# A change to a kernel

A Trainium2 kernel in raw Bass. Each change is traced through the code before it is run; then its result is given, and at the end why.

## The inputs

From the reference program:

~~~python
kernel_name = 'mk_early_fusion_d1_tok_img1024_r4_171921'
~~~

The reference program's inputs, by name, type and shape:

~~~text
x: float32 [16, 3, 112, 112]
txt: float32 [16, 77, 256]
L0_tok_W: float32 [256, 768]
L0_tok_b: float32 [256]
L0_attn_W_attn: float32 [3072, 256]
L0_attn_b_attn: float32 [3072]
L0_attn_W_proj: float32 [256, 1024]
L0_attn_b_proj: float32 [256]
L0_ffn_in_proj_w: float32 [4, 768, 256]
L0_ffn_in_proj_b: float32 [4, 768]
L0_ffn_out_proj_w: float32 [4, 256, 256]
L0_ffn_out_proj_b: float32 [4, 256]
L0_ffn_ln1_w: float32 [4, 256]
L0_ffn_ln1_b: float32 [4, 256]
L0_ffn_lin1_w: float32 [4, 1024, 256]
L0_ffn_lin1_b: float32 [4, 1024]
L0_ffn_lin2_w: float32 [4, 256, 1024]
L0_ffn_lin2_b: float32 [4, 256]
L0_ffn_ln2_w: float32 [4, 256]
L0_ffn_ln2_b: float32 [4, 256]
L0_ffn_gate_w: float32 [4, 256]
L0_ffn_gate_b: float32 [4]
~~~

## The kernel

This version passes the check below. Parts that the changes do not touch are left out, as marked.

~~~python
from contextlib import ExitStack
import concourse.bass as bass
from concourse import mybir
F32 = mybir.dt.float32
F32R = mybir.dt.float32r
U32 = mybir.dt.uint32
ALU = mybir.AluOpType
ACT = mybir.ActivationFunctionType
AX_X = mybir.AxisListType.X
B = 16
T = 126
NI = 49
D = 256
KD = D // 128
NP = 6
H = 16
G = 4
J = H // G
HD = 64
KY = H * HD // 128
ED = D // H
E = 4
K = 2
SLOTS = B * K
DFF = 1024
KF = DFF // 128
BUDGET = 49
EXTRA = 56 - BUDGET
EPS = 1e-5
FULL = 3.0e38
TAKEN = -3.4e38
OFF = 1.0e38
C_ID = 0
C_E16 = C_ID + 128
C_HEAD = C_E16 + B * K
NC = C_HEAD + 2
# ... lines 37 to 42 left out
class Turn:
    def __init__(self, pair, c):
        self.pair, self.c, self.par = pair, c, c % 2
    def n(self, per=1, j=0):
        return self.pair * (2 * per) + (per * self.c + j)
    def halves(self, per, j):
        return self.pair * per + (per * (self.c // 2) + j)
    def back(self, k):
        return Turn(self.pair, self.c - k)
    def first(self):
        return isinstance(self.pair, int) and self.c == 0
def at_least(eng, sem, value):
    if isinstance(value, int) and value <= 0:
        return
    eng.wait_ge(sem, value)
def apart(eng):
    eng.nop(nofuse=True)
class Chain:
    def __init__(self, eng, sem, turn, per):
        self.eng, self.sem, self.turn, self.per, self.j = eng, sem, turn, per, 0
    def __call__(self, ins):
        self.j += 1
        assert self.j <= self.per
        ins.then_inc(self.sem, 1)
        self.eng.wait_ge(self.sem, self.turn.n(self.per, self.j))
        apart(self.eng)
    def end(self):
        assert self.j == self.per, self.j
# ... lines 71 to 77 left out
def pipeline(eng, step, n, depth=3):
    def stages(t):
        return [0 <= t - k < n for k in range(depth)]
    first = depth + 1 + (n - depth - 1) % 2
    for t in range(first):
        step(Turn(0, t), stages(t))
    with eng.Fori(0, (n - first) // 2) as pair:
        for k in range(2):
            step(Turn(pair, first + k), [True] * depth)
    for t in range(n, n + depth - 1):
        step(Turn(0, t), stages(t))
def early_fusion_layer(nc, patches, txt, consts, masks_in, w_tok, b_tok, w_qkv, b_qk, b_v, w_proj, b_proj,
                       w_qk, w_v, w_out, w_l1, w_l2, b_qk_e, b_l1, vec_a, vec_b, gate_w, gate_b, out):
    top = ExitStack()
    with top:
        def sem(name):
            return top.enter_context(nc.semaphore(name))
        def sb(name, shape, dt=F32, ctx=top):
# ... lines 96 to 102 stand in the diff
        va = sb("va", [T, E, NVA])
# ... lines 104 to 109 stand in the diff
        loaded_masks = sem("loaded_masks")
# ... lines 111 to 114 left out
        loaded_bv = sem("loaded_bv")
# ... lines 116 to 121 stand in the diff
                return sb("attn_" + name, shape, dt, ph)
            masks = s1("masks", [T, NM])
            wtok = s1("wtok", [128, NP, D])
            wqkv = s1("wqkv", [128, KD, 3 * H * HD])
# ... lines 126 to 142 left out
            rstd = s1("rstd", [T, 1])
# ... lines 144 to 149 stand in the diff
            qT = [s1(f"qT{i}", [128, H // 2, T]) for i in range(2)]
            kT = [s1(f"kT{i}", [128, H // 2, T]) for i in range(2)]
            V = [s1(f"V{i}", [T, H, HD + 1]) for i in range(2)]
# ... lines 153 to 159 left out
            att = s1("att", [T, G, J, T])
            nm = s1("nm", [T, G, J])
# ... lines 162 to 167 stand in the diff
            wval_high, wval_low = sem("wval_high"), sem("wval_low")
# ... lines 169 to 173 left out
            set_up, bqs_set, ch_h2 = sem("set_up"), sem("bqs_set"), sem("ch_h2")
# ... lines 175 to 178 left out
            PT_copied, yT_copied = sem("PT_copied"), sem("yT_copied")
# ... lines 180 to 188 stand in the diff
                    def load(a, first=False):
                        if not first:
                            sp.wait_ge(tok_done, a.n(1, -1))
                        sp.dma_start(patch[a.par][:, :, :], patches[a.n()]).then_inc(in_patch[a.par], 16)
                        if not first:
                            sp.wait_ge(hb_done, a.n(1, -1))
                            sp.wait_ge(z_done, a.n(1, -1))
                        sp.dma_start(h[a.par][NI:T, :], txt[a.n()]).then_inc(in_txt[a.par], 16)
                    def load_w(part):
                        cols = slice(part * H * HD, (part + 1) * H * HD)
                        sp.dma_start(wqkv[:, :, cols], w_qkv[:, :, cols]).then_inc(loaded_wqkv[part], 16)
                    load(Turn(0, 0), True)
                    sp.dma_start(wtok[:, :, :], w_tok).then_inc(loaded_tok, 16)
# ... lines 202 to 205 left out
                    sp.dma_start(wproj[:, :, :], w_proj).then_inc(loaded_proj, 16)
# ... lines 207 to 210 left out
                def _(pe):
                    mm = nc.tensor.matmul
# ... lines 213 to 257 left out
                    def scores(c, half):
                        if half == 0:
                            pe.wait_ge(q_copied, c.n(2, 2))
                            pe.wait_ge(k_copied, c.n(2, 2))
                            at_least(pe, y_done, c.n(4, 0))
                            at_least(pe, yT_low, c.n(2, 0))
                        for j in range(J):
                            for q in range(2):
                                rows, chunk = slice(64 * q, 64 * q + 64), half * 4 + j
                                last = mm(heads_ps[half * 2 + q][0:T, j * T:(j + 1) * T], qT[c.par][rows, chunk, :],
                                          kT[c.par][rows, chunk, :], start=True, stop=True)
                                if j == J - 1:
# ... lines 270 to 275 left out
                    def weigh_v(c, g):
                        pe.wait_ge(PT_copied, c.n(4, g + 1))
                        if g == 0:
                            pe.wait_ge(v_copied, c.n(2, 2))
                        for j in range(J):
                            head = g // 2 * 8 + 2 * j + g % 2
# ... lines 282 to 287 stand in the diff
                            c8 = f * 4 + j
                            last = nc.tensor.transpose(heads_ps[2 * f][:, j * T:(j + 1) * T],
                                                       y[:, 2 * c8:2 * c8 + 2, :].rearrange("p a d -> p (a d)"), idT)
                        last.then_inc(yT_done, 1)
                    def project(c, f):
                        pe.wait_ge(yT_low, c.n(2, f + 1))
                        for c8 in range(f * 4, f * 4 + 4):
                            last = three_passes(nc.tensor, x0[0:T, 0:D], (yT_h[:, c8, :], yT_l[:, c8, :]),
                                                (wproj_h[:, c8, :], wproj_l[:, c8, :]), c8 == 0, c8 == KY - 1)
# ... lines 297 to 303 stand in the diff
                            qk_fill(m, 0)
# ... lines 305 to 316 left out
                        if on[1]:
# ... lines 318 to 320 left out
                            mm(x1[0:T, 0:T], masks[:, M_UP:M_UP + T], relu0[:, :],
                               start=True, stop=True).then_inc(ff_done, 1)
                        if on[2]:
                            weigh_v(c, 0)
# ... lines 325 to 330 stand in the diff
                        if on[1]:
                            v_fill(m, 0)
                        if on[2]:
                            transpose_y(c, 0)
                            weigh_v(c, 2)
                            weigh_v(c, 3)
                        if on[1]:
                            v_fill(m, 1)
                        if on[2]:
# ... lines 340 to 348 left out
                        if on[0]:
# ... lines 350 to 363 stand in the diff
                        low_part(v, wtok_l[:, k:k + 2, :], wtok[:, k:k + 2, :], wtok_h[:, k:k + 2, :]).then_inc(wtok_low, 1)
                    dve.wait_ge(loaded_btok, 16)
                    def biased_scores(c, g):
# ... lines 367 to 371 left out
                        v.tensor_tensor(att[:, g, :, :], heads_ps[g][0:T, 0:J * T].rearrange("p (j k) -> p j k", j=J),
                                        bm[c.par][:, :].unsqueeze(1).to_broadcast([T, J, T]), ALU.add).then_inc(ch_c, 1)
# ... lines 374 to 388 left out
                    def outputs_of_heads(c, g):
# ... lines 390 to 393 left out
                        v.reciprocal(rden[:, g, :].unsqueeze(2), got[:, :, HD:HD + 1]).then_inc(ch_c, 1)
                        dve.wait_ge(ch_c, c.n(8, 4 + g + 1))
                        yv = y[:, :, :].rearrange("p (f j q) d -> p f q j d", f=2, q=2)
                        v.tensor_tensor(yv[:, g // 2, g % 2, :, :], got[:, :, 0:HD],
                                        rden[:, g, :].unsqueeze(2).to_broadcast([T, J, HD]),
                                        ALU.mult).then_inc(y_done, 1)
                    def tokens_and_stats(a):
                        link = Chain(dve, ch_a, a, 1)
                        dve.wait_ge(tok_done, a.n(1, 1))
                        at_least(dve, hb_done, a.n(1, -1))
                        v.tensor_tensor(h[a.par][0:NI, :], x0[0:NI, 0:D], btok[:, :], ALU.add).then_inc(h_done, 1)
# ... lines 405 to 415 left out
                    def norm(a):
                        dve.wait_ge(stats_done, a.n(1, 1))
                        dve.wait_ge(rstd_done, a.n(1, 1))
                        at_least(dve, zT_done, a.n())
                        v.tensor_scalar(z[:, :], h[a.par][:, :], mv[:, 0:1], rstd[:, 0:1],
                                        ALU.subtract, ALU.mult).then_inc(z_done, 1)
                    def step(t, on):
                        a, m, c, d = t, t.back(1), t.back(2), t.back(3)
                        link = Chain(dve, ch_t, m, 16)
                        def take(rounds):
                            for r in rounds:
                                src = order if r == 0 else left
                                link(v.max(eight[:, :], src[:, :]))
                                link(v.match_replace(left[:, :], eight[:, :], src[:, :], TAKEN))
                        if on[2]:
                            biased_scores(c, 0)
                            biased_scores(c, 1)
# ... lines 433 to 439 stand in the diff
                            apart(dve)
                            v.bn_stats(st2[:, :], hc).then_inc(ch_h2, 1)
                            dve.wait_ge(ch_h2, d.n(2, 2))
                            apart(dve)
                            v.bn_aggr(mv2[:, :], st2[:, :]).then_inc(h2_done, 1)
# ... lines 445 to 451 left out
                        if on[1]:
# ... lines 453 to 456 left out
                            v.scalar_tensor_tensor(out=relu0[:, :], in0=x1[0:T, 0:T], scalar=0.0,
                                                   in1=masks[:, M_KEEP:M_KEEP + T], op0=ALU.max,
                                                   op1=ALU.mult).then_inc(relu_done, 1)
                            copy_k(m, 1)
                            dve.wait_ge(ff_done, m.n(1, 1))
                            link(v.scalar_tensor_tensor(out=order[:, 0:T], in0=x1[0:T, 0:T], scalar=-1.0,
                                                        in1=masks[:, M_ORDER:M_ORDER + T], op0=ALU.mult, op1=ALU.add))
# ... lines 464 to 466 left out
                        if on[1]:
                            take((0, 1))
# ... lines 469 to 475 stand in the diff
                            outputs_of_heads(c, 2)
                            outputs_of_heads(c, 3)
                        if on[1]:
                            if m.first():
                                dve.wait_ge(loaded_bv, 16)
                        if on[2]:
# ... lines 482 to 488 stand in the diff
                            copy_v(m, 1)
                            take((5, 6))
                            link(v.scalar_tensor_tensor(out=kept[:, :], in0=left[:, 0:T], scalar=TAKEN,
                                                        in1=idT, op0=ALU.is_equal, op1=ALU.max))
                            v.scalar_tensor_tensor(out=pen[:, :], in0=kept[:, :], scalar=OFF,
                                                   in1=masks[:, M_PEN:M_PEN + T], op0=ALU.mult,
                                                   op1=ALU.add).then_inc(ch_h, 1)
                            dve.wait_ge(ch_h, m.n(1, 1))
                            v.scalar_tensor_tensor(out=bm[m.par][:, :], in0=x1[0:T, 0:T], scalar=-1.0,
                                                   in1=pen[:, :], op0=ALU.mult, op1=ALU.add).then_inc(bm_done, 1)
# ... lines 499 to 501 left out
                def _(act):
                    act.dma_start(cst[:, :], consts).then_inc(loaded_const, 16)
                    act.dma_start(btok[:, :], b_tok.partition_broadcast(NI)).then_inc(loaded_btok, 16)
                    act.dma_start(bproj[:, :], b_proj.partition_broadcast(T)).then_inc(loaded_bproj, 16)
# ... lines 506 to 511 left out
                    act.dma_start(bv[:, :], b_v.partition_broadcast(T)).then_inc(loaded_bv, 16)
                    act.wait_ge(loaded_bqk, 16)
                    a.mul(bqs[:, :], bqk[:, 0:8], HD ** -0.5).then_inc(bqs_set, 1)
# ... lines 515 to 528 left out
                    def copy_pt(c, g):
# ... lines 530 to 532 left out
                        a.copy(PT[:, g, :, :].rearrange("p j k -> p (j k)"), heads_ps[g][0:T, 0:J * T]).then_inc(PT_copied, 1)
                    def copy_yt(c, f):
                        act.wait_ge(yT_done, c.n(2, f + 1))
                        if f == 0:
                            at_least(act, proj_done, c.n())
# ... lines 538 to 548 stand in the diff
                            copy_q(m, 0)
# ... lines 550 to 560 left out
                        if on[2]:
                            copy_pt(c, 2)
# ... lines 563 to 568 stand in the diff
                            at_least(act, zT_low, a_.n())
                            a.copy(zT[:, :, :].rearrange("p c k -> p (c k)"), q0[:, 0:KD * T]).then_inc(zT_copied, 1)
                        if a_.first():
                            act.wait_ge(loaded_wqkv[2], 16)
# ... lines 573 to 580 stand in the diff
                    g.memset(half_exp[:, :], -0.5).then_inc(pool_consts, 1)
                    pool.wait_ge(pool_consts, 1)
                    def step(t, on):
                        a, c = t, t.back(2)
                        if on[0]:
# ... lines 586 to 595 left out
                            link = Chain(pool, ch_pa, a, 1)
# ... lines 597 to 601 left out
                            g.tensor_tensor(rstd[:, :], ve[:, :], half_exp[:, :], ALU.pow).then_inc(rstd_done, 1)
                            apart(pool)
                            g.tensor_tensor(h2[:, bass.ds(a.n(), 1), :].rearrange("p a d -> p (a d)"),
                                            h[a.par][:, :], bproj[:, :], ALU.add).then_inc(hb_done, 1)
# ... lines 606 to 611 left out
                            if a.first():
                                pool.wait_ge(wval_high, 1)
                                low_part(g, wval_l[:, :, :], wqkv[:, :, 2 * H * HD:3 * H * HD], wval_h[:, :, :]).then_inc(wval_low, 1)
                            if t.back(1).first():
# ... lines 616 to 622 stand in the diff
                            mr = mr2[:, bass.ds(c.n(), 1), :].rearrange("p a d -> p (a d)")
# ... lines 624 to 630 stand in the diff
                return sb("moe_" + name, shape, dt, ph)
            wqk_s = [s2(f"wqk_s{i}", [128, KD, 2 * D]) for i in range(2)]
            wl1_s = [s2(f"wl1_s{i}", [128, KD, DFF]) for i in range(2)]
            wl2_h, wl2_l = (s2(f"wl2_{x}", [128, KF, E, D], F32R) for x in "hl")
# ... lines 635 to 645 stand in the diff
            idx8 = s2("idx8", [B, 8], U32)
            ex = s2("ex", [B, 8])
            den = s2("den", [B, 1])
# ... lines 649 to 654 stand in the diff
            eV = [s2(f"eV{i}", [T, H, ED + 1]) for i in range(2)]
# ... lines 656 to 658 left out
            enm = s2("enm", [T, G, J])
            eP = s2("eP", [T, G, J, T])
            ePT = s2("ePT", [T, 2, J, T])
            erd = s2("erd", [T, G, J])
            eo = s2("eo", [T, H, ED])
# ... lines 664 to 670 stand in the diff
            bqk_e = s2("bqk_e", [128, 4, E])
            bq_masked = s2("bq_masked", [128, 2, 2, E])
            bl1 = s2("bl1", [128, KF, E])
            hidden = s2("hidden", [128, 4, T])
            hT_h, hT_l = (s2(f"hT_{x}", [128, KF, T], F32R) for x in "hl")
            st1, st2b = s2("st1", [T, 6]), s2("st2b", [T, 6])
# ... lines 677 to 692 stand in the diff
            eS, eMax, eExp, eT, ePTc = sem("eS"), sem("eMax"), sem("eExp"), sem("eT"), sem("ePTc")
# ... lines 694 to 700 left out
            def expert(eng, s):
                return eng.value_load(chosen[0:1, bass.ds(s.n(), 1)], min_val=0, max_val=E - 1)
            def vec_of(table, e, col, n):
                return table[:, bass.ds(e, 1), col:col + n].rearrange("p e n -> p (e n)")
# ... lines 705 to 718 stand in the diff
                            e = expert(sp, a)
                            at_least(sp, qkT_mm, a.n(1, -1))
                            sp.dma_start(wqk_s[a.par][:, :, :], w_qk[bass.ds(e, 1)].rearrange("e p k n -> p (e k) n")
                                         ).then_inc(in_wqk[a.par], 16)
                        if on[2]:
                            e = expert(sp, c)
                            if isinstance(c.pair, int) and c.c < 2:
                                sp.wait_ge(wl2_low_pool, c.c + 1)
                            at_least(sp, l1_mm, c.n(2, -2))
                            sp.dma_start(wl1_s[c.par][:, :, :], w_l1[bass.ds(e, 1)].rearrange("e p k n -> p (e k) n")
                                         ).then_inc(in_wl1[c.par], 16)
                        if on[6] and o.par == 1:
# ... lines 731 to 764 stand in the diff
                        def scores(half):
                            for j in range(J):
                                for r in (2 * half, 2 * half + 1):
                                    rows = slice(32 * r, 32 * r + 32)
                                    last = mm(heads_ps[r][0:T, j * T:(j + 1) * T], eqT[b.par][rows, j % 2, j // 2, :],
# ... lines 770 to 806 left out
                        def linear2(ks):
                            for k in ks:
                                if k % 4 == 0:
                                    pe.wait_ge(hT_low, c.n(2, k // 4 + 1))
                                high, low = (w[:, k, bass.ds(ec, 1), :].rearrange("p e n -> p (e n)") for w in (wl2_h, wl2_l))
                                last = three_passes(nc.tensor, q0[0:T, 0:D], (hT_h[:, k, :], hT_l[:, k, :]), (high, low),
                                                    k == 0, k == KF - 1)
                            if ks[-1] == KF - 1:
                                last.then_inc(l2_mm, 1)
                        if on[0] and a.par == 0:
                            pe.wait_ge(z2_done, a.halves(1, 1))
# ... lines 818 to 873 left out
                        if on[1]:
# ... lines 875 to 880 left out
                            for k in range(KD):
                                last = nc.tensor.transpose(x0[:, k * T:(k + 1) * T],
# ... lines 883 to 889 stand in the diff
                                pe.wait_ge(hT_cp, c.n(2, 2))
                            elif on[0]:
                                pe.wait_ge(v_cp, a.n(1, 1))
                            for k in range(KD):
                                last = mm(q1[0:T, 0:D], oT[:, k, :],
                                          wout[:, k, bass.ds(eb, 1), :].rearrange("p e n -> p (e n)"),
# ... lines 896 to 902 stand in the diff
                    v = nc.vector
# ... lines 904 to 934 stand in the diff
                    v.reciprocal(rde[:, :], den[:, :]).then_inc(ge_v, 1)
                    dve.wait_ge(ge_v, 7)
                    v.tensor_scalar(gk[:, :], ex[:, 0:K], rde[:, 0:1], None, ALU.mult).then_inc(ge_v, 1)
# ... lines 938 to 947 stand in the diff
                        def greatest(r):
                            dve.wait_ge(eS, b.n(4, r + 1))
                            v.tensor_reduce(enm[:, r, :], heads_ps[r][0:T, 0:J * T].rearrange("p (j k) -> p j k", j=J),
# ... lines 951 to 955 left out
                        if on[3]:
# ... lines 957 to 959 left out
                            v.tensor_tensor(r2[:, :], q0[0:T, 0:D], xb[:, :], ALU.add).then_inc(ch2, 1)
                            dve.wait_ge(ch2, d.n(2, 1))
                            apart(dve)
                            v.bn_stats(st2b[:, :], r2[:, :]).then_inc(ch2, 1)
# ... lines 964 to 969 left out
                        if on[0]:
# ... lines 971 to 979 left out
                            v.tensor_tensor(ekT[a.par][:, :, :], x1[:, KD * T:2 * KD * T].rearrange("p (c k) -> p c k", c=KD),
                                            bqk_e[:, 2:4, bass.ds(e, 1)].to_broadcast([128, KD, T]), ALU.add).then_inc(qkT_cp, 1)
# ... lines 982 to 986 left out
                        def copy_pt(r):
                            dve.wait_ge(eT, b.n(4, r + 1))
                            at_least(dve, ePV, b.n(4, 0) if r < 2 else b.n(4, r - 1))
                            v.tensor_copy(ePT[:, r % 2, :, :].rearrange("p j k -> p (j k)"),
                                          heads_ps[r][0:T, 0:J * T]).then_inc(ePTc, 1)
                        def outputs_of_heads(r):
# ... lines 993 to 1000 left out
                            v.tensor_tensor(ov[:, :, r, :, :], got[:, :, :, 0:ED],
                                            erd[:, r, :].rearrange("p (c q) -> p c q", c=2).unsqueeze(3).to_broadcast([T, 2, 2, ED]),
                                            ALU.mult).then_inc(eY, 1)
# ... lines 1004 to 1027 left out
                        if on[0] and a.par == 1:
                            dve.wait_ge(z2T_done, a.halves(1, 1))
                            dve.wait_ge(zb_done, a.n(1, 1))
                            norm2(z2[:, :], a.halves(1, 1) % B).then_inc(z2_done, 1)
                        if on[1]:
# ... lines 1033 to 1035 left out
                            v.tensor_tensor(r1[:, :], q1[0:T, 0:D], zb[b.par][:, :], ALU.add).then_inc(ch1, 1)
                            dve.wait_ge(ch1, b.n(2, 1))
                            apart(dve)
                            v.bn_stats(st1[:, :], r1[:, :]).then_inc(ch1, 1)
# ... lines 1040 to 1043 left out
                            if b.first():
                                dve.wait_ge(ld_vb, 16)
                            dve.wait_ge(r1_done, b.n(1, 1))
                            dve.wait_ge(rs1_done, b.n(1, 1))
                            v.tensor_scalar(r1[:, :], r1[:, :], mv1[:, 0:1], rs1[:, 0:1],
                                            ALU.subtract, ALU.mult).then_inc(ch3, 1)
                            dve.wait_ge(ch3, b.n(2, 1))
                            v.tensor_tensor(r1[:, :], r1[:, :], vec_of(vb, eb, V_W1, D), ALU.mult).then_inc(ch3, 1)
# ... lines 1052 to 1054 left out
                            v.tensor_tensor(x1s[:, :], r1[:, :], vec_of(vb, eb, V_B1, D), ALU.add).then_inc(x1_done, 1)
                    pipeline(dve, step, SLOTS, 4)
                @block.scalar
                def _(act):
                    a_ = nc.scalar
                    for e in range(E):
                        act.dma_start(stage[e].rearrange("p (k n) -> p k n", k=KF), w_l2[:, :, e, :]).then_inc(in_stage[e], 16)
                    act.dma_start(vb[:, :, :], vec_b.partition_broadcast(T)).then_inc(ld_vb, 16)
# ... lines 1063 to 1079 stand in the diff
                            act.wait_ge(z2T_done, a.halves(1, 1))
                            at_least(act, v_mm, a.n())
                            a_.copy(z2T[:, :, :].rearrange("p c k -> p (c k)"), x0[:, 0:KD * T]).then_inc(z2T_copied, 1)
# ... lines 1083 to 1090 left out
                        def hidden_layer(f):
# ... lines 1092 to 1100 left out
                            a_.copy(hT_h[:, 4 * f:4 * f + 4, :], hidden[:, :, :]).then_inc(hT_cp, 1)
# ... lines 1102 to 1104 left out
                        if on[2]:
# ... lines 1106 to 1108 left out
                            a_.copy(x1T[:, :, :].rearrange("p c k -> p (c k)"), x0[:, 0:KD * T]).then_inc(x1T_cp, 1)
# ... lines 1110 to 1115 left out
                        if on[1]:
                            act.wait_ge(oT_done, b.n(1, 1))
                            at_least(act, out_mm, b.n())
                            a_.copy(oT[:, :, :].rearrange("p c k -> p (c k)"), x0[:, 0:KD * T]).then_inc(oT_cp, 1)
# ... lines 1120 to 1124 left out
                def _(pool):
                    g = nc.gpsimd
                    for e in range(2):
                        pool.wait_ge(wl2_high, e + 1)
# ... lines 1129 to 1135 stand in the diff
                        if on[0]:
                            e = expert(pool, a)
                            pool.wait_ge(z2_done, a.halves(1, 1))
                            at_least(pool, r1_done, a.n(1, -1))
                            apart(pool)
                            g.tensor_tensor(zb[a.par][:, :], z2[:, :], vec_of(va, e, V_OUT, D), ALU.add).then_inc(zb_done, 1)
                        if on[1]:
                            e = expert(pool, b)
                            link = Chain(pool, p1, b, 1)
# ... lines 1145 to 1149 left out
                            g.tensor_tensor(rs1[:, :], ve1[:, :], half_exp[:, :], ALU.pow).then_inc(rs1_done, 1)
# ... lines 1151 to 1154 left out
                        if on[2]:
                            e = expert(pool, c)
                            link = Chain(pool, p2, c, 6)
# ... lines 1158 to 1174 left out
                            g.tensor_tensor(hb, r2[:, :], hb, ALU.add).then_inc(acc_done, 1)
# ... lines 1176 to 1232 left out
~~~

## The check

Each version is built for the chip and then run in the instruction-level simulator with its race detector on. The run must end, and the outputs must be finite and agree with the reference within bounds. A version can fail by a data race, a semaphore race, a deadlock, NaN or inf, wrong values, a read of memory that it has not written, or a refusal by the build. The simulator fills memory that was never written with NaN and refuses most reads of bytes that still belong to an earlier tile.

## Change 1, to the kernel above

~~~diff
--- before.py
+++ after.py
@@ -96,7 +96,6 @@
             return ctx.enter_context(nc.sbuf_tensor(name, shape, dt))
         banks = [top.enter_context(nc.psum_tensor(f"bank{i}", [128, 512], F32)) for i in range(8)]
         heads_ps, q0, q1, x0, x1 = banks[0:4], banks[4], banks[5], banks[6], banks[7]
-        idx_dram = nc.dram_tensor("chosen_experts", [B, K], U32).ap()
         cst = sb("cst", [128, NC])
         wv = sb("wv", [128, KD, E, D])
         wout = sb("wout", [128, KD, E, D])
@@ -104,6 +103,10 @@
         h2 = sb("h2", [T, B, D])
         mr2 = sb("mr2", [T, B, 2])
         half_exp = sb("half_exp", [T, 1])
+        ones = sb("ones", [128, T])
+        mean = sb("mean", [128, KD, B])
+        gw = sb("gw", [128, KD, E])
+        gb = sb("gb", [B, E])
         ident = cst[:, C_ID:C_ID + 128]
         idT = cst[0:T, C_ID:C_ID + T]
         loaded_const = sem("loaded_const")
@@ -116,6 +119,7 @@
         loaded_bproj = sem("loaded_bproj")
         loaded_proj = sem("loaded_proj")
         loaded_experts = sem("loaded_experts")
+        loaded_gate = sem("loaded_gate")
         pool_consts = sem("pool_consts")
         with ExitStack() as ph:
             def s1(name, shape, dt=F32):
@@ -144,6 +148,7 @@
             st2 = s1("st2", [T, 6])
             mv2 = s1("mv2", [T, 2])
             ve2 = s1("ve2", [T, 1])
+            rstd2 = s1("rstd2", [T, 1])
             zT = s1("zT", [128, KD, T])
             zT_h = s1("zT_h", [128, KD, T], F32R)
             zT_l = s1("zT_l", [128, KD, T], F32R)
@@ -162,6 +167,7 @@
             PT = s1("PT", [T, G, J, T])
             rden = s1("rden", [T, G, J])
             y = s1("y", [T, H, HD])
+            z2 = s1("z2", [T, D])
             yT_h = s1("yT_h", [128, KY, T], F32R)
             yT_l = s1("yT_l", [128, KY, T], F32R)
             wtok_high, wtok_low = sem("wtok_high"), sem("wtok_low")
@@ -180,9 +186,11 @@
             h_done, stats_done, z_done = sem("h_done"), sem("stats_done"), sem("z_done")
             k_copied, v_copied, att_done, y_done = sem("k_copied"), sem("v_copied"), sem("att_done"), sem("y_done")
             relu_done, bm_done, h2_done = sem("relu_done"), sem("bm_done"), sem("h2_done")
-            rstd_done, hb_done, rstd2_done = sem("rstd_done"), sem("hb_done"), sem("rstd2_done")
+            rstd_done, hb_done = sem("rstd_done"), sem("hb_done")
             ch_a, ch_t, ch_c, ch_h = sem("ch_a"), sem("ch_t"), sem("ch_c"), sem("ch_h")
             ch_pa, ch_pc = sem("ch_pa"), sem("ch_pc")
+            rstd2_copied = sem("rstd2_copied")
+            z2_set, sum_done, mean_done = sem("z2_set"), sem("sum_done"), sem("mean_done")
             with nc.Block() as block:
                 @block.sync
                 def _(sp):
@@ -282,6 +290,13 @@
                             last = mm(heads_ps[g][0:T, j * (HD + 1):(j + 1) * (HD + 1)], PT[:, g, j, :],
                                       V[c.par][:, head, :], start=True, stop=True)
                         last.then_inc(pv_done, 1)
+                    def sum_tokens(d):
+                        pe.wait_ge(z2_set, d.n(1, 1))
+                        at_least(pe, mean_done, d.n())
+                        for k in range(KD):
+                            last = mm(x1[:, 2 * T + k:2 * T + k + 1], z2[:, k * 128:(k + 1) * 128], ones[0:T, 0:1],
+                                      start=True, stop=True)
+                        last.then_inc(sum_done, 1)
                     def transpose_y(c, f):
                         pe.wait_ge(y_done, c.n(4, 2 * f + 2))
                         for j in range(4):
@@ -297,7 +312,7 @@
                         if f == 1:
                             last.then_inc(proj_done, 1)
                     def step(t, on):
-                        a, m, c = t, t.back(1), t.back(2)
+                        a, m, c, d = t, t.back(1), t.back(2), t.back(3)
                         if on[2]:
                             scores(c, 0)
                         if on[1]:
@@ -325,6 +340,8 @@
                             weigh_v(c, 1)
                         if on[0]:
                             tokens(a)
+                        if on[3]:
+                            sum_tokens(d)
                         if on[2]:
                             transpose_p(c, 2)
                             transpose_p(c, 3)
@@ -350,14 +367,15 @@
                             transpose_z(a)
                         if on[2]:
                             project(c, 1)
-                    pipeline(pe, step, B)
+                    pipeline(pe, step, B, 4)
                 @block.vector
                 def _(dve):
                     v = nc.vector
                     v.memset(order[:, T:T + EXTRA], FULL).then_inc(set_up, 1)
                     for i in range(2):
                         v.memset(V[i][:, :, HD:HD + 1], 1.0).then_inc(set_up, 1)
-                    dve.wait_ge(set_up, 3)
+                    v.memset(ones[:, :], 1.0).then_inc(set_up, 1)
+                    dve.wait_ge(set_up, 4)
                     dve.wait_ge(loaded_tok, 16)
                     for k in range(0, NP, 2):
                         dve.wait_ge(wtok_high, k // 2 + 1)
@@ -433,7 +451,7 @@
                         if on[3]:
                             dve.wait_ge(proj_done, d.n(1, 1))
                             dve.wait_ge(hb_done, d.n(1, 1))
-                            at_least(dve, rstd2_done, d.n())
+                            at_least(dve, z2_set, d.n())
                             hc = h2[:, bass.ds(d.n(), 1), :].rearrange("p a d -> p (a d)")
                             v.tensor_tensor(hc, hc, x0[0:T, 0:D], ALU.add).then_inc(ch_h2, 1)
                             dve.wait_ge(ch_h2, d.n(2, 1))
@@ -469,7 +487,7 @@
                         if on[0]:
                             tokens_and_stats(a)
                         if on[1]:
-                            take((2, 3))
+                            take((2,))
                         if on[0]:
                             norm(a)
                         if on[2]:
@@ -482,7 +500,7 @@
                             low_yt(c, 0)
                         if on[1]:
                             copy_v(m, 0)
-                            take((4,))
+                            take((3, 4))
                         if on[2]:
                             low_yt(c, 1)
                         if on[1]:
@@ -538,11 +556,13 @@
                         a.copy(yT_h[:, 4 * f:4 * f + 4, :].rearrange("p c k -> p (c k)"),
                                heads_ps[2 * f][:, 0:4 * T]).then_inc(yT_copied, 1)
                     def load_experts():
+                        act.dma_start(gw[:, :, :], gate_w).then_inc(loaded_gate, 16)
+                        act.dma_start(gb[:, :], gate_b.partition_broadcast(B)).then_inc(loaded_gate, 16)
                         act.dma_start(va[:, :, :], vec_a.partition_broadcast(T)).then_inc(loaded_experts, 16)
                         act.dma_start(wv[:, :, :, :], w_v).then_inc(loaded_experts, 16)
                         act.dma_start(wout[:, :, :, :], w_out).then_inc(loaded_experts, 16)
                     def step(t, on):
-                        a_, m, c = t, t.back(1), t.back(2)
+                        a_, m, c, d = t, t.back(1), t.back(2), t.back(3)
                         if on[2]:
                             exps(c, 0)
                         if on[1]:
@@ -563,6 +583,9 @@
                             copy_pt(c, 3)
                             copy_yt(c, 0)
                             copy_yt(c, 1)
+                        if on[3]:
+                            act.wait_ge(sum_done, d.n(1, 1))
+                            a.mul(mean[:, :, bass.ds(d.n(), 1)], x1[:, 2 * T:2 * T + KD].unsqueeze(2), 1.0 / T).then_inc(mean_done, 1)
                         if on[0]:
                             act.wait_ge(zT_done, a_.n(1, 1))
                             at_least(act, qkv_done, a_.n(6, 0))
@@ -573,8 +596,9 @@
                             a.copy(wval_h[:, :, :], wqkv[:, :, 2 * H * HD:3 * H * HD]).then_inc(wval_high, 1)
                         if m.first():
                             load_experts()
-                    pipeline(act, step, B)
+                    pipeline(act, step, B, 4)
                     act.wait_ge(loaded_experts, 48)
+                    act.wait_ge(loaded_gate, 32)
                 @block.gpsimd
                 def _(pool):
                     g = nc.gpsimd
@@ -616,7 +640,7 @@
                                 pool.wait_ge(wproj_high, 1)
                                 low_part(g, wproj_l[:, :, :], wproj[:, :, :], wproj_h[:, :, :]).then_inc(wproj_low, 1)
                         if on[2]:
-                            link = Chain(pool, ch_pc, c, 1)
+                            link = Chain(pool, ch_pc, c, 2)
                             pool.wait_ge(h2_done, c.n(1, 1))
                             apart(pool)
                             link(g.tensor_scalar(ve2[:, :], mv2[:, 1:2], EPS, None, ALU.add))
@@ -624,7 +648,15 @@
                             apart(pool)
                             g.tensor_copy(mr[:, 0:1], mv2[:, 0:1])
                             apart(pool)
-                            g.tensor_tensor(mr[:, 1:2], ve2[:, :], half_exp[:, :], ALU.pow).then_inc(rstd2_done, 1)
+                            link(g.tensor_tensor(mr[:, 1:2], ve2[:, :], half_exp[:, :], ALU.pow))
+                            at_least(pool, sum_done, c.n())
+                            apart(pool)
+                            g.tensor_copy(rstd2[:, :], mr[:, 1:2]).then_inc(rstd2_copied, 1)
+                            pool.wait_ge(rstd2_copied, c.n(1, 1))
+                            apart(pool)
+                            g.tensor_scalar(z2[:, :], h2[:, bass.ds(c.n(), 1), :].rearrange("p a d -> p (a d)"),
+                                            mv2[:, 0:1], rstd2[:, 0:1], ALU.subtract, ALU.mult).then_inc(z2_set, 1)
+                            link.end()
                     pipeline(pool, step, B)
         with ExitStack() as ph:
             def s2(name, shape, dt=F32):
@@ -635,11 +667,7 @@
             stage = [w[:, :, :].rearrange("p k n -> p (k n)") for w in wl1_s]
             stage += [s2(f"stage{i}", [128, KF * D])[:, :] for i in range(2)]
             vb = s2("vb", [T, E, NVB])
-            gw = s2("gw", [128, KD, E])
-            gb = s2("gb", [B, E])
-            ones = s2("ones", [128, T])
             z2 = s2("z2", [T, D])
-            mean = s2("mean", [128, KD, B])
             lg = s2("lg", [B, 8])
             top8 = s2("top8", [B, 8])
             ntop = s2("ntop", [B, 1])
@@ -649,6 +677,8 @@
             rde = s2("rde", [B, 1])
             gk = s2("gk", [B, K])
             gd = s2("gd", [B, B, K])
+            idx_f = s2("idx_f", [B, K])
+            idx_diag = s2("idx_diag", [B, B, K])
             chosen = s2("chosen", [1, SLOTS], U32)
             gate = s2("gate", [T, SLOTS])
             z2T = s2("z2T", [128, KD, T])
@@ -664,7 +694,6 @@
             oT = s2("oT", [128, KD, T])
             r1 = s2("r1", [T, D])
             r2 = s2("r2", [T, D])
-            zz = [r1, r2]
             x1s = s2("x1s", [T, D])
             xb = s2("xb", [T, D])
             x1T = s2("x1T", [128, KD, T])
@@ -677,16 +706,15 @@
             mv1, mv2b = s2("mv1", [T, 2]), s2("mv2b", [T, 2])
             ve1, ve2b = s2("ve1", [T, 1]), s2("ve2b", [T, 1])
             rs1, rs2 = s2("rs1", [T, 1]), s2("rs2", [T, 1])
-            ld_bias, ld_gate, ld_vb = sem("ld_bias"), sem("ld_gate"), sem("ld_vb")
+            ld_bias, ld_vb = sem("ld_bias"), sem("ld_vb")
             in_stage = [sem(f"in_stage{i}") for i in range(E)]
             wl2_high, wl2_low_pool, wl2_low_dve = sem("wl2_high"), sem("wl2_low_pool"), sem("wl2_low_dve")
             hidden_done, hT_low = sem("hidden_done"), sem("hT_low")
             in_wqk = [sem(f"in_wqk{i}") for i in range(2)]
             in_wl1 = [sem(f"in_wl1{i}") for i in range(2)]
-            ones_set, ge_z, ge_sum, ge_mean = sem("ones_set"), sem("ge_z"), sem("ge_sum"), sem("ge_mean")
             ge_lg, ge_v, ge_ntop, ge_ex = sem("ge_lg"), sem("ge_v"), sem("ge_ntop"), sem("ge_ex")
             ge_diag, ge_bc, ge_gate, ge_idx = sem("ge_diag"), sem("ge_bc"), sem("ge_gate"), sem("ge_idx")
-            idx_out, idx_in = sem("idx_out"), sem("idx_in")
+            ge_idx_diag, ge_idx_row, idx_in = sem("ge_idx_diag"), sem("ge_idx_row"), sem("idx_in")
             z2_done, z2T_done, z2T_copied = sem("z2_done"), sem("z2T_done"), sem("z2T_copied")
             v_mm, v_cp, zb_done = sem("v_mm"), sem("v_cp"), sem("zb_done")
             qkT_mm, qkT_cp, bq_set = sem("qkT_mm"), sem("qkT_cp"), sem("bq_set")
@@ -705,14 +733,8 @@
             with nc.Block() as block:
                 @block.sync
                 def _(sp):
-                    sp.dma_start(gw[:, :, :], gate_w).then_inc(ld_gate, 16)
-                    sp.dma_start(gb[:, :], gate_b.partition_broadcast(B)).then_inc(ld_gate, 16)
                     sp.dma_start(bqk_e[:, :, :], b_qk_e).then_inc(ld_bias, 16)
                     sp.dma_start(bl1[:, :, :], b_l1).then_inc(ld_bias, 16)
-                    sp.wait_ge(ge_idx, 1)
-                    sp.dma_start(idx_dram, idx8[:, 0:K]).then_inc(idx_out, 16)
-                    sp.wait_ge(idx_out, 16)
-                    sp.dma_start(chosen[:, :], idx_dram.rearrange("b k -> (b k)").unsqueeze(0)).then_inc(idx_in, 16)
                     def step(t, on):
                         a, c, o = t, t.back(2), t.back(6)
                         if on[0]:
@@ -731,34 +753,22 @@
                             sp.wait_ge(acc_done, o.n(1, 1))
                             b = o.halves(1, 0)
                             sp.dma_start(out[b], h2[:, bass.ds(b, 1), :].rearrange("p a d -> p (a d)")).then_inc(stored, 16)
-                    sp.wait_ge(idx_in, 16)
+                    sp.wait_ge(idx_in, 1)
                     pipeline(sp, step, SLOTS, 7)
                     sp.wait_ge(stored, 16 * B)
                 @block.tensor
                 def _(pe):
                     mm = nc.tensor.matmul
-                    pe.wait_ge(ones_set, 1)
-                    def sums(b):
-                        pe.wait_ge(ge_z, b.n(1, 1))
-                        at_least(pe, ge_mean, b.n(1, -1))
-                        for c in range(KD):
-                            last = mm((x0, x1)[b.par][:, c:c + 1], zz[b.par][:, c * 128:(c + 1) * 128], ones[0:T, 0:1],
-                                      start=True, stop=True)
-                        last.then_inc(ge_sum, 1)
-                    for k in range(2):
-                        sums(Turn(0, k))
-                    with pe.Fori(0, B // 2 - 1) as pair:
-                        for k in range(2):
-                            sums(Turn(pair, 2 + k))
-                    pe.wait_ge(ge_mean, B)
-                    pe.wait_ge(ld_gate, 32)
                     for c in range(KD):
                         last = mm(x0[0:B, 0:E], mean[:, c, :], gw[:, c, :], start=(c == 0), stop=(c == KD - 1))
                     last.then_inc(ge_lg, 1)
+                    pe.wait_ge(ge_idx_diag, 1)
+                    mm(x0[0:1, 2 * T:2 * T + SLOTS], ones[0:B, 0:1], idx_diag[:, :, :].rearrange("p b k -> p (b k)"),
+                       start=True, stop=True).then_inc(ge_idx_row, 1)
                     pe.wait_ge(ge_diag, 1)
                     mm(x1[0:T, 0:SLOTS], ones[0:B, :], gd[:, :, :].rearrange("p b k -> p (b k)"),
                        start=True, stop=True).then_inc(ge_bc, 1)
-                    pe.wait_ge(idx_in, 16)
+                    pe.wait_ge(idx_in, 1)
                     pe.wait_ge(ge_gate, 1)
                     def step(t, on):
                         a, b, c = t, t.back(1), t.back(2)
@@ -883,7 +893,7 @@
                                                            eo[:, 8 * k:8 * k + 8, :].rearrange("p h d -> p (h d)"), idT)
                             last.then_inc(oT_done, 1)
                         if on[2]:
-                            linear2(range(2, 4))
+                            linear2(range(2, 5))
                         if on[1]:
                             pe.wait_ge(oT_cp, b.n(1, 1))
                             if on[2]:
@@ -896,7 +906,7 @@
                                           start=(k == 0), stop=(k == KD - 1))
                             last.then_inc(out_mm, 1)
                         if on[2]:
-                            linear2(range(4, KF))
+                            linear2(range(5, KF))
                     pipeline(pe, step, SLOTS)
                 @block.vector
                 def _(dve):
@@ -904,31 +914,26 @@
                     v.memset(lg[:, :], -FULL).then_inc(ge_v, 1)
                     for i in range(2):
                         v.memset(eV[i][:, :, ED:ED + 1], 1.0).then_inc(ge_v, 1)
-                    v.memset(ones[:, :], 1.0).then_inc(ones_set, 1)
                     def norm2(dst, b):
                         mr = mr2[:, bass.ds(b, 1), :].rearrange("p a d -> p (a d)")
                         return v.tensor_scalar(dst, h2[:, bass.ds(b, 1), :].rearrange("p a d -> p (a d)"),
                                                mr[:, 0:1], mr[:, 1:2], ALU.subtract, ALU.mult)
-                    for i in range(2):
-                        norm2(zz[i][:, :], i).then_inc(ge_z, 1)
-                    with dve.Fori(0, B // 2 - 1) as pair:
-                        for k in range(2):
-                            b = Turn(pair, 2 + k)
-                            dve.wait_ge(ge_sum, b.n(1, -1))
-                            norm2(zz[k][:, :], b.n()).then_inc(ge_z, 1)
-                    dve.wait_ge(ld_bias, 32)
-                    for q in range(2):
-                        v.tensor_scalar(bq_masked[:, q, :, :], bqk_e[:, 0:2, :], cst[:, C_HEAD + q:C_HEAD + q + 1], None,
-                                        ALU.mult).then_inc(bq_set, 1)
+                    norm2(z2[:, :], 0).then_inc(z2_done, 1)
                     dve.wait_ge(ge_lg, 1)
                     dve.wait_ge(ge_v, 3)
-                    dve.wait_ge(ld_gate, 32)
                     v.tensor_tensor(lg[:, 0:E], x0[0:B, 0:E], gb[:, :], ALU.add).then_inc(ge_v, 1)
                     dve.wait_ge(ge_v, 4)
                     v.max(top8[:, :], lg[:, :]).then_inc(ge_v, 1)
                     dve.wait_ge(ge_v, 5)
                     v.max_index(idx8[:, :], top8[:, :], lg[:, :]).then_inc(ge_idx, 1)
                     v.tensor_scalar(ntop[:, :], top8[:, 0:1], -1.0, None, ALU.mult).then_inc(ge_ntop, 1)
+                    dve.wait_ge(ge_idx, 1)
+                    v.tensor_copy(idx_f[:, :], idx8[:, 0:K]).then_inc(ge_idx, 1)
+                    dve.wait_ge(ge_idx, 2)
+                    v.tensor_tensor(idx_diag[:, :, :], cst[0:B, C_E16:C_E16 + B * K].rearrange("p (b k) -> p b k", k=K),
+                                    idx_f[:, :].unsqueeze(1).to_broadcast([B, B, K]), ALU.mult).then_inc(ge_idx_diag, 1)
+                    dve.wait_ge(ge_idx_row, 1)
+                    v.tensor_copy(chosen[:, :], x0[0:1, 2 * T:2 * T + SLOTS]).then_inc(idx_in, 1)
                     dve.wait_ge(ge_ex, 1)
                     v.tensor_reduce(den[:, :], ex[:, :], AX_X, ALU.add).then_inc(ge_v, 1)
                     dve.wait_ge(ge_v, 6)
@@ -938,10 +943,13 @@
                     dve.wait_ge(ge_v, 8)
                     v.tensor_tensor(gd[:, :, :], cst[0:B, C_E16:C_E16 + B * K].rearrange("p (b k) -> p b k", k=K),
                                     gk[:, :].unsqueeze(1).to_broadcast([B, B, K]), ALU.mult).then_inc(ge_diag, 1)
-                    norm2(z2[:, :], 0).then_inc(z2_done, 1)
                     dve.wait_ge(ge_bc, 1)
                     v.tensor_copy(gate[:, :], x1[0:T, 0:SLOTS]).then_inc(ge_gate, 1)
-                    dve.wait_ge(idx_in, 16)
+                    dve.wait_ge(idx_in, 1)
+                    dve.wait_ge(ld_bias, 32)
+                    for q in range(2):
+                        v.tensor_scalar(bq_masked[:, q, :, :], bqk_e[:, 0:2, :], cst[:, C_HEAD + q:C_HEAD + q + 1], None,
+                                        ALU.mult).then_inc(bq_set, 1)
                     dve.wait_ge(bq_set, 2)
                     def step(t, on):
                         a, b, c, d = t, t.back(1), t.back(2), t.back(3)
@@ -1063,17 +1071,12 @@
                     def high_weights(e):
                         act.wait_ge(in_stage[e], 16)
                         a_.copy(wl2_h[:, :, e, :], stage[e].rearrange("p (k n) -> p k n", k=KF)).then_inc(wl2_high, 1)
-                    with act.Fori(0, B // 2) as pair:
-                        for k in range(2):
-                            b = Turn(pair, k)
-                            act.wait_ge(ge_sum, b.n(1, 1))
-                            a_.mul(mean[:, :, bass.ds(b.n(), 1)], (x0, x1)[k][:, 0:KD].unsqueeze(2), 1.0 / T).then_inc(ge_mean, 1)
                     act.wait_ge(ge_ntop, 1)
                     a_.activation(ex[:, :], top8[:, :], ACT.Exp, bias=ntop[:, 0:1]).then_inc(ge_ex, 1)
                     high_weights(0)
                     high_weights(1)
                     act.wait_ge(ld_bias, 32)
-                    act.wait_ge(idx_in, 16)
+                    act.wait_ge(idx_in, 1)
                     def step(t, on):
                         a, b, c = t, t.back(1), t.back(2)
                         if on[0] and a.par == 0:
@@ -1129,7 +1132,7 @@
                         low_part(g, wl2_l[:, :, e, :], stage[e].rearrange("p (k n) -> p k n", k=KF),
                                  wl2_h[:, :, e, :]).then_inc(wl2_low_pool, 1)
                     pool.wait_ge(ge_gate, 1)
-                    pool.wait_ge(idx_in, 16)
+                    pool.wait_ge(idx_in, 1)
                     pool.wait_ge(ld_vb, 16)
                     def step(t, on):
                         a, b, c = t, t.back(1), t.back(2)
~~~

### Trace

1. Hunks in order.
- `idx_dram` goes. `ones`, `mean`, `gw`, `gb`, `loaded_gate` move to the top level.
- Phase one gains `rstd2`, `z2`, and semaphores `rstd2_copied`, `z2_set`, `sum_done`, `mean_done`; `rstd2_done` goes.
- PE gains `sum_tokens(d)` into `x1[:, 2T+k]` (bank 7) and depth 4.
- DVE sets `ones`, guards with `z2_set`, and regroups `take`.
- ACT loads `gw`, `gb`, writes `mean`, runs at depth 4.
- Pool computes `z2`.
- Phase two loses the sums loop and the DRAM trip of the indices; `idx_f`, `idx_diag` and a matmul into `x0[0:1, 252:284]` fill `chosen`.
- `idx_in` is waited at 1. `z2_done` moves up, `bq_masked` moves down, and `linear2` splits at 5.

2. Loop counts. At depth 4 and n=16, `first = 4+1+(11 % 2) = 6`, the loop has 5 pairs covering t=6..15, and the tail is t=16..18. Item d=15 falls at t=18. For t=6, `back(3)` gives c=3, n=2·pair+3. Pool stays at depth 3 and handles c=15 at t=17. Every item is met once on each engine.

3. Can the new ring lock? Take t=5, d=2. PE reaches `pe.wait_ge(z2_set, d.n(1, 1))`, value 3, after `tokens(a)`. Pool gives that in its step 4, after `pool.wait_ge(h2_done, c.n(1, 1))`, value 3. DVE gives h2_done 3 in its step 5, right after `biased_scores(c, 0)` and `(c, 1)`, which need PE scores issued earlier in step 5, and `proj_done` 3 from PE step 4. Pool also needs `sum_done` 2, from PE step 4. PE's `at_least(pe, mean_done, d.n())`, value 2, is ACT step 4. DVE's `z2_set` 2 is Pool step 3. Every edge points backwards. At t=3, d=0 the zero waits vanish.

4. Pool operands. `link` with per=2 is called twice, so `link.end()` holds and the waits are ch_pc 2c+1 and 2c+2. `mr[:, 1:2]` is complete before the copy to `rstd2`; `rstd2_copied` c+1 is waited before `z2` reads it. Is `rstd2` rewritten too early? Its next write waits `sum_done` c, which follows PE's wait on z2_set c, so the reader has finished. `mv2` is read by the z2 instruction, and DVE rewrites it only after z2_set reaches d. All are SBUF operands with fp32 scalars, which the GpSimd can reach.

5. `ones` on PE: DVE waits `set_up` 4 before anything else, and h2_done, then z2_set, carry that order to PE. Other waits on `set_up` may lie in left-out lines; none is printed. Shapes: lhsT [126,128], rhs [126,1], out [128,1], columns 252 and 253 of 512.

6. Does `start=True` in bank 7 spoil a partial sum? The Trainium skill's PSUM page says it clears bits over the bank's written quadrants, not data. The printed x1 user, `mm(x1[0:T, 0:T], masks...)`, is a single start-and-stop group. The distance data that `bm` reads later lies in columns 0..125 and keeps its bytes.

7. Can PE overwrite x1 bytes that ACT still reads? Sums of d+1 wait `mean_done` d+1. Bytes are therefore ordered. The next step's x1 fill for m depends on zT of the same item, whose `zT_copied` ACT issues after the mean instruction on a FIFO queue.

8. Bank 7 by bank and not by byte: PE writes columns 252–253 in step t after ff_done, while DVE reads `x1[0:T, 0:T]` for `order` and, at the step's end, for `bm`. ACT reads columns 252–253 as well. The printed waits tie `sum_tokens` to h2_done, which precedes `order` on DVE, so nothing printed puts the `order` read before the sum. ACT's mean against the DVE `bm` read is likewise unordered. The PSUM page says two engines on one bank and quadrant at once raise a collision, whatever the bytes. Actual overlap needs the tiny matmul to land in that short read: the sum waits five Pool instructions after h2_done, while DVE goes on to relu, `copy_k` and `order`. The `bm` read follows `take((5, 6))`, which comes late. A possible fault, dependent on timing and on the detector working by bank.

9. Phase two start. PE reads `mean`, `gw` without a wait. ACT ends phase one with `act.wait_ge(loaded_gate, 32)` and has issued the last mean. The crossing rests on the block's end, on which `h2` and `mr2` also rest: DVE's `norm2(z2[:, :], 0)` has no wait either. The two gate loads total 32, so no partial count is used.

10. Index path. `idx8` is complete at ge_idx 1, `idx_f` at 2. `idx_diag[b,b',k] = E16·idx_f[b,k]`; summing over b with ones gives idx[b',k], in the same b-then-k order as the DRAM copy. Values 0..3 are exact in fp32. PE writes x0 columns 252..283 after `ge_idx_diag`, which follows DVE's read of the logits in x0, so no bank overlap. DVE copies PSUM to U32 `chosen` and increments idx_in; all engines wait 1. The gate path then waits ge_v 6, 7, 8 with unchanged counts: three memsets, lg 4, top8 5, den 6.

11. `z2_done` earlier: PE still waits idx_in and ge_gate before its steps, so no x0 transpose starts early. `bq_masked` has its waits `ld_bias` 32 before and `bq_set` 2 after. The removed `ones_set`, `ge_z`, `ge_sum`, `ge_mean`, `ld_gate` leave no printed waits. `zz` has no printed user left.

12. `linear2(range(2, 5))` now waits hT_low 2c+2 before out_mm. Could that low part wait on out_mm? Before the change PE already waited `hT_cp` 2c+2 before the out product, so ACT produces it first. The hT_low producer is left out; on DVE the printed block after r1 is on[1] work, so the low part most likely precedes it.

13. `take`: (0,1),(2,),(3,4),(5,6) keeps 14 links, plus 2 more, equal to 16. Space: phase one grows about 1.7 KB; the total cannot be formed from the printed lines. Phase two grows 136 bytes.

14. Weighing. No certain fault appears. The riskiest new access is `sum_tokens` writing bank 7, closed by bytes through `at_least(pe, mean_done, d.n())` but not by bank against DVE's x1 reads. A pass is expected, with a bank conflict as the main alternative.

Verdict before the run: it passes the check (chance of passing: 69 in 100).

### Result

The version failed with a data race.

~~~text
PsumBankConflict: PSUM bank conflict (core 0): PE WRITE(bank7) and the earlier DVE READ(bank7) both use PSUM bank 7, partitions 0-31, and nothing orders them: the earlier instruction is DVE instruction #98 and engine PE is only synchronized with DVE instructions through #96.
Prior Instruction I-1900 : DVE TensorScalarPtr wait:S[ff_done]>=3 out=[dt.float32@attn_order_set:[[133, 126], [1, 126]]] in=[dt.float32@bank7_set:[[512, 126], [1, 126]], -1, dt.float32@attn_masks_set+252:[[504, 126], [1, 126]]] op0=AluOpType.mult reverse0=False op1=AluOpType.add reverse1=False apply_transpose=False is_tensor_scalar_addr=False is_scalar_tensor_tensor=True is_tensor_tensor_scan=False negate_second_output=False  update:S[ch_t]++1
Current Instruction I-497 :  PE Matmult wait:S[z2_set]>=1 out=[dt.float32@bank7_set+252:[[512, 128], [1, 1]]] in=[dt.float32@ones_set:[[126, 126], [1, 1]], dt.float32@attn_z2_set:[[256, 126], [1, 128]]] start_tensor_calc=True stop_tensor_calc=True tile_size=(128, 128) tile_position=(0, 0) 
~~~

## Trying a fix

Step 8 found this. PE's I-497 writes `bank7_set+252` behind `z2_set` 1 only; DVE #98, I-1900, is the `order` read, and PE knows DVE through #96. The later `bm` read is equally open. A repair must put the sum behind `bm_done`, and ACT's `mean` read before PE's next x1 fill.

~~~diff
--- before.py
+++ after.py
@@ -293,5 +293,4 @@
                     def sum_tokens(d):
                         pe.wait_ge(z2_set, d.n(1, 1))
-                        at_least(pe, mean_done, d.n())
                         for k in range(KD):
                             last = mm(x1[:, 2 * T + k:2 * T + k + 1], z2[:, k * 128:(k + 1) * 128], ones[0:T, 0:1],
@@ -314,4 +313,5 @@
                     def step(t, on):
                         a, m, c, d = t, t.back(1), t.back(2), t.back(3)
+                        at_least(pe, mean_done, d.n())
                         if on[2]:
                             scores(c, 0)
@@ -341,6 +341,4 @@
                         if on[0]:
                             tokens(a)
-                        if on[3]:
-                            sum_tokens(d)
                         if on[2]:
                             transpose_p(c, 2)
@@ -368,4 +366,8 @@
                         if on[2]:
                             project(c, 1)
+                        if on[3]:
+                            if on[1]:
+                                pe.wait_ge(bm_done, m.n(1, 1))
+                            sum_tokens(d)
                     pipeline(pe, step, B, 4)
                 @block.vector
~~~

`bm_done` m+1 follows every printed DVE read of x1 in the step, and the earlier `mean_done` wait keeps the next fill off ACT's read. DVE's `bm` needs nothing printed after `project(c, 1)`, so no cycle appears; the `on[1]` guard stops the count at 16. ACT's `zT` copy now waits for the end of PE's step, which left-out waits could turn into a deadlock. Phase two, not yet reached, may hide another fault. Chance of passing: 80 in 100.

The patched version passed the check.

The run confirms that the patch closes the reported conflict; no chip ran it. It cures the fault and keeps the sums in phase one. The first paragraph's "must put the sum behind `bm_done`" is too strong: a bank whose accesses are already ordered against the sum would also serve. The sum now comes after `project(c, 1)`, and ACT's `zT` copy waits behind it. No run tested the moved `mean_done` wait alone.

## Why change 1 failed

The PSUM page of the Trainium skill gives the deciding rule, and the check applies it: two engines in one bank and quadrant need an order, even at disjoint columns.

Before the change no sum used bank 7 while the distance data was read there. The sums ran in phase two, where `ge_sum` and `ge_mean` passed x0 and x1 between PE and ACT and no `order` or `bm` read remained.

A chip is exposed: if the accesses overlap in time, the PSUM page says error 1004 and mostly wrong data for the reader. Not run.

The trace in hindsight. Step 8 found this pair and wrote that "nothing printed puts the `order` read before the sum". It then called the conflict "A possible fault, dependent on timing and on the detector working by bank", and step 14 wrote "No certain fault appears" and forecast a pass; both were wrong. The check's text names a race detector, and the PSUM page guards by bank and quadrant; the accesses did not have to overlap to fail.

Step 8's second pair, ACT's mean read against the `bm` read, was not reported. In the patched version the sum waits `bm_done`, and ACT reads after `sum_done`.

Step 3's "Every edge points backwards" is too strong: Pool step 4 waits on `h2_done` from DVE step 5. No cycle follows from the printed lines. Step 7's dependence of the next x1 fill on `zT_copied` rests on lines not printed; the patched version waits `mean_done` at the start of PE's step instead.

To carry over. When work is added to a PSUM bank that other engines already use, require an order, such as a wait chain, between it and every other engine's access in that bank and quadrant, whatever the columns. A pair that no line, printed or left out, orders is a fault under a race detector that works by bank and quadrant, not a matter of timing.
